# Reordered schedule for the last two half-images: next scores moved ahead of attention and of two output products, with remapped semaphore counts

A Trainium2 kernel in raw Bass, reviewed for correctness before it was run.

## The reference

~~~python
import numpy as np
import jax
import jax.numpy as jnp
def _softmax(x, axis=-1):
    return jax.nn.softmax(x, axis=axis)
def _gelu(x):
    return jax.nn.gelu(x, approximate=True)
def _silu(x):
    return jax.nn.silu(x)
def _sigmoid(x):
    return jax.nn.sigmoid(x)
def _layernorm(x, axis=-1, eps=1e-5):
    m = jnp.mean(x, axis=axis, keepdims=True)
    v = jnp.var(x, axis=axis, keepdims=True)
    return (x - m) / jnp.sqrt(v + eps)
def _scatter_add(tgt, idx, src, axis=0):
    return tgt.at[idx].add(src)
def _segment_sum(src, seg, n):
    return jax.ops.segment_sum(src, seg, n)
kernel_name = 'mk_conv_seq_d1_conv_nchw1024_6e6e71'
def setup_inputs(seed: int = 0):
    np.random.seed(seed)
    _w = jnp.asarray
    def _rec_inputs():
        import jax
        import jax.numpy as jnp
        _gk = jax.random.key(seed)
        x = -0.000125 + 0.9999 * jax.random.normal(jax.random.fold_in(_gk, 1), (32, 1024, 32, 32), jnp.float32)
        return x
    x = _rec_inputs()
    def _L0_conv_setup():
        import jax, jax.numpy as jnp
        import numpy as np
        HPLANES = 256
        def _maxpool2(x):
            B, C, H, W = x.shape
            return x.reshape(B, C, H // 2, 2, W // 2, 2).max(axis=(3, 5))
        key = jax.random.key(seed)
        ks = jax.random.split(key, 5)
        B, C, H, W = (32, 1024, 32, 32)
        hp = HPLANES
        std = 0.01
        return {'x': jax.random.normal(ks[0], (B, C, H, W), jnp.float32), 'theta_w': jax.random.normal(ks[1], (hp, C), jnp.float32) * std, 'theta_b': jnp.zeros((hp,), jnp.float32), 'phi_w': jax.random.normal(ks[2], (hp, C), jnp.float32) * std, 'phi_b': jnp.zeros((hp,), jnp.float32), 'g_w': jax.random.normal(ks[3], (hp, C), jnp.float32) * std, 'g_b': jnp.zeros((hp,), jnp.float32), 'z_w': jax.random.normal(ks[4], (C, hp), jnp.float32) * std, 'z_b': jnp.zeros((C,), jnp.float32)}
    _L0_conv_all = _L0_conv_setup()
    _L0_conv_in = {k: v for k, v in _L0_conv_all.items() if k in ('theta_w', 'theta_b', 'phi_w', 'phi_b', 'g_w', 'g_b', 'z_w', 'z_b', )}
    del _L0_conv_all
    return {
        "x": x,
        "L0_conv_theta_w": _L0_conv_in["theta_w"],
        "L0_conv_theta_b": _L0_conv_in["theta_b"],
        "L0_conv_phi_w": _L0_conv_in["phi_w"],
        "L0_conv_phi_b": _L0_conv_in["phi_b"],
        "L0_conv_g_w": _L0_conv_in["g_w"],
        "L0_conv_g_b": _L0_conv_in["g_b"],
        "L0_conv_z_w": _L0_conv_in["z_w"],
        "L0_conv_z_b": _L0_conv_in["z_b"],
    }
def reference(x, L0_conv_theta_w, L0_conv_theta_b, L0_conv_phi_w, L0_conv_phi_b, L0_conv_g_w, L0_conv_g_b, L0_conv_z_w, L0_conv_z_b):
    import jax
    import jax.numpy as jnp
    def _L0_conv_ref(x, theta_w, theta_b, phi_w, phi_b, g_w, g_b, z_w, z_b):
        import jax, jax.numpy as jnp
        import numpy as np
        HPLANES = 256
        def _maxpool2(x):
            B, C, H, W = x.shape
            return x.reshape(B, C, H // 2, 2, W // 2, 2).max(axis=(3, 5))
        B, C, H, W = x.shape
        hp = theta_w.shape[0]
        q = jnp.einsum('bchw,dc->bdhw', x, theta_w) + theta_b[None, :, None, None]
        q = q.reshape(B, hp, H * W)
        xpool = _maxpool2(x)
        k = jnp.einsum('bchw,dc->bdhw', xpool, phi_w) + phi_b[None, :, None, None]
        k = k.reshape(B, hp, -1)
        v = jnp.einsum('bchw,dc->bdhw', xpool, g_w) + g_b[None, :, None, None]
        v = v.reshape(B, hp, -1)
        qk = jnp.einsum('bdn,bdm->bnm', q, k) * hp ** (-0.5)
        p = jax.nn.softmax(qk, axis=-1)
        vp = jnp.einsum('bdm,bnm->bdn', v, p)
        vp = vp.reshape(B, hp, H, W)
        out = jnp.einsum('bdhw,cd->bchw', vp, z_w) + z_b[None, :, None, None]
        return out + x
    def _gn(v, G=32, eps=1e-5):
        B_, C_, H_, W_ = v.shape
        g = v.reshape(B_, G, C_ // G, H_, W_)
        m = jnp.mean(g, axis=(2, 3, 4), keepdims=True)
        s = jnp.var(g, axis=(2, 3, 4), keepdims=True)
        return ((g - m) / jnp.sqrt(s + eps)).reshape(v.shape)
    def _ln_c(v, eps=1e-6):
        m = jnp.mean(v, axis=1, keepdims=True)
        s = jnp.var(v, axis=1, keepdims=True)
        return (v - m) / jnp.sqrt(s + eps)
    def _ln_t(v, eps=1e-5):
        m = jnp.mean(v, axis=-1, keepdims=True)
        s = jnp.var(v, axis=-1, keepdims=True)
        return (v - m) / jnp.sqrt(s + eps)
    def _to_tokens(v):
        B_, C_, H_, W_ = v.shape
        return v.reshape(B_, C_, H_ * W_).transpose(0, 2, 1)
    def _from_tokens(t, like):
        B_, C_, H_, W_ = like.shape
        return t.transpose(0, 2, 1).reshape(B_, C_, H_, W_)
    x = _L0_conv_ref(x, L0_conv_theta_w, L0_conv_theta_b, L0_conv_phi_w, L0_conv_phi_b, L0_conv_g_w, L0_conv_g_b, L0_conv_z_w, L0_conv_z_b)
    return x
_drawn_inputs = setup_inputs
def setup_inputs(seed=0):
    import zlib
    import numpy as np
    out = dict(_drawn_inputs(seed))
    spreads = {'L0_conv_theta_b': (0.0, 0.8),
     'L0_conv_phi_b': (0.0, 0.8),
     'L0_conv_g_b': (0.0, 0.467),
     'L0_conv_z_b': (0.0, 0.1)}
    factors = {'L0_conv_theta_w': 8.0, 'L0_conv_phi_w': 8.0}
    for name, (base, spread) in spreads.items():
        noise = np.random.default_rng([zlib.crc32(name.encode()), seed]).standard_normal(out[name].shape)
        drawn = base * np.exp(spread * noise) if base else spread * noise
        out[name] = jnp.asarray(drawn.astype(out[name].dtype))
    for name, factor in factors.items():
        out[name] = (out[name] * factor).astype(out[name].dtype)
    return out
~~~

## The kernel before

This version passed the check below.

~~~python
import concourse.bass as bass
from concourse import mybir
from contextlib import ExitStack
P = 128
Q = 32
IMAGES = 32
C = 1024
D = 256
SIDE = 32
N = SIDE * SIDE
M = N // 4
KT = C // P
DT = D // P
MT = M // P
H = N // 2
MH = M // 2
NT = H // P
HALVES = 2 * IMAGES
PERIOD = 2
FIRST = 2
TAIL = 4
TURNS = (HALVES - FIRST - TAIL) // PERIOD
CH = 4
KC = KT // CH
XB = 4
XS = 4
SCALE = float(D) ** -0.5
PIECES = 4
WP = KT * D // PIECES
THETA, PHI, G = range(3)
TH_B, PH_B, G_B, Z_B = 0, DT, 2 * DT, 3 * DT
NB = 3 * DT + KT
HI, LO = 0, 1
PRODUCTS = ((HI, HI), (HI, LO), (LO, HI))
HB = H // 2
TB = KT // 2
A11, A12, S4, A22N, S1, S2, S3 = range(7)
B11, B21, T3, B22, T1, T2, T4 = range(7)
B12 = T3
SPLITS = ((B11, T3), (T1, T4 + 1), (T3, T1))
P1, P2, P6, P5, P7, P3, P4 = range(7)
A_TOP, U_TOP, C11, V_BOT, C22, C12, C21 = range(7)
SUMS = 14
def non_local_block(nc, x, theta_wt, phi_wt, g_wt, z_wt, biases, out):
    f32 = mybir.dt.float32
    f32r = mybir.dt.float32r
    ALU = mybir.AluOpType
    ACT = mybir.ActivationFunctionType
    AX = mybir.AxisListType
    x_v = x.rearrange("b (k p) (j n) -> b j p k n", p=P, j=2)
    out_v = out.rearrange("b (k p) (j n) -> b j p k n", p=P, j=2)
    weights_dram = [w.rearrange("(c k p) d -> c p k d", c=PIECES, p=P) for w in (theta_wt, phi_wt, g_wt)]
    z_dram = z_wt.rearrange("(t p) (c n) -> c t p n", p=P, n=WP)
    with ExitStack() as ctx:
        def sb(name, shape, dt):
            return ctx.enter_context(nc.sbuf_tensor(name, shape, dt))
        def sem(name):
            return ctx.enter_context(nc.semaphore(name))
        theta = [sb(f"theta_{s}", [P, KT, D], f32r) for s in ("hi", "lo")]
        phi = [sb(f"phi_{s}", [P, KT, D], f32r) for s in ("hi", "lo")]
        gw = [sb(f"g_{s}", [P, KT, D], f32r) for s in ("hi", "lo")]
        weights = [theta, phi, gw]
        zw = [sb(f"z_{s}", [P, 7, TB * P], f32r) for s in ("hi", "lo")]
        bias = sb("bias", [P, NB], f32)
        phi_bias = sb("phi_bias", [P, DT], f32)
        xb = [sb(f"x{i}", [P, KC, H], f32) for i in range(XB)]
        xs = [[sb(f"x_split_{s}{i}", [P, KC, H], f32r) for s in ("hi", "lo")] for i in range(XS)]
        x_top = [sb(f"x_top{i}", [P, TB, H], f32) for i in range(2)]
        x_bot = sb("x_bot", [P, TB, H], f32)
        pooled = sb("pooled", [P, KT, MH], f32)
        xp = [sb(f"xp_{s}", [P, KT, M], f32r) for s in ("hi", "lo")]
        q = [sb(f"q_{s}", [P, DT, H], f32r) for s in ("hi", "lo")]
        k = [sb(f"k_{s}", [P, DT, M], f32r) for s in ("hi", "lo")]
        vt = [sb(f"vt_{s}", [P, MT, D], f32r) for s in ("hi", "lo")]
        probs = sb("probs", [P, NT, M], f32)
        negmax = sb("negmax", [P, NT], f32)
        rowsum = sb("rowsum", [P, NT], f32)
        rowinv = sb("rowinv", [P, NT], f32)
        pt_raw = sb("pt_raw", [P, MT, H], f32)
        pt = [sb(f"pt_{s}", [P, MT, H], f32r) for s in ("hi", "lo")]
        att_f = sb("att_f", [P, 8, HB], f32)
        att = [sb(f"att_{s}", [P, 7, HB], f32r) for s in ("hi", "lo")]
        bank = [ctx.enter_context(nc.psum_tensor(f"bank{i}", [P, 512], f32)) for i in range(8)]
        q_bank = bank[0:2]
        s_bank = bank[2:4]
        a_bank = bank[4:6]
        k_bank, v_bank = bank[2], bank[6]
        o_y, o_v, o_x = bank[2:4], bank[4:6], bank[6:8]
        w_loaded = [[sem(f"w_loaded{i}{p}") for p in range(PIECES)] for i in range(len(weights))]
        z_loaded = [sem(f"z_loaded{p}") for p in range(PIECES)]
        bias_loaded = sem("bias_loaded")
        x_loaded = [sem(f"x_loaded{i}") for i in range(XB)]
        top_loaded = [[sem(f"top_loaded{i}{j}") for j in range(2)] for i in range(2)]
        bot_loaded = [sem(f"bot_loaded{j}") for j in range(2)]
        top_stored = [sem(f"top_stored{i}") for i in range(2)]
        bot_stored = [sem(f"bot_stored{j}") for j in range(2)]
        top_ready = sem("top_ready")
        bot_ready = sem("bot_ready")
        w_hi = sem("w_hi")
        w_ready = sem("w_ready")
        z_sum = sem("z_sum")
        z_hi = sem("z_hi")
        z_ready = sem("z_ready")
        phi_bias_ready = sem("phi_bias_ready")
        x_hi = sem("x_hi")
        x_ready = sem("x_ready")
        x_used = sem("x_used")
        pooled_done = sem("pooled_done")
        xp_hi = sem("xp_hi")
        xp_ready = sem("xp_ready")
        q_done = sem("q_done")
        q_hi = sem("q_hi")
        q_ready = sem("q_ready")
        k_done = sem("k_done")
        k_hi = sem("k_hi")
        k_ready = sem("k_ready")
        v_done = sem("v_done")
        v_hi = sem("v_hi")
        v_ready = sem("v_ready")
        s_done = sem("s_done")
        max_ready = sem("max_ready")
        exp_done = sem("exp_done")
        inv_done = sem("inv_done")
        p_ready = sem("p_ready")
        pt_raw_done = sem("pt_raw_done")
        pt_hi = sem("pt_hi")
        pt_ready = sem("pt_ready")
        a_done = sem("a_done")
        att_copied = sem("att_copied")
        t_done = sem("t_done")
        att_hi = sem("att_hi")
        att_ready = sem("att_ready")
        o_done = sem("o_done")
        o_added = sem("o_added")
        def raw(t):
            return t.bitcast(f32)
        def flat(t):
            return t[:, :, :].rearrange("p a b -> p (a b)")
        def piece(i, p, part):
            return flat(weights[i][part])[:, p * WP:(p + 1) * WP]
        def staged(i, p):
            return (x_top[0], x_bot, x_top[1])[i][:, p, :]
        def z_sums(i):
            return flat(att_f)[:, i * WP:(i + 1) * WP]
        def steps(eng, step):
            step(0, 0)
            step(0, 1)
            with eng.Fori(0, TURNS) as turn:
                for s in range(FIRST, FIRST + PERIOD):
                    step(turn, s)
            for s in range(FIRST, FIRST + TAIL):
                step(TURNS, s)
        def exists(turn, s, ahead):
            return not isinstance(turn, int) or PERIOD * turn + s + ahead < HALVES
        def begun(turn, s, least):
            return not isinstance(turn, int) or PERIOD * turn + s >= least
        def upto(turn, s, each, more):
            return turn * (PERIOD * each) + (s * each + more)
        def image_of(turn, s, more=0):
            return turn * (PERIOD // 2) + (s // 2 + more)
        def chunk_loads(turn, s, c):
            return turn * (PERIOD * CH // XB * 16) + 16 * ((CH * s + c) // XB + 1)
        def x_chunk(s, c):
            return xb[(CH * s + c) % XB]
        def x_split(s, c):
            return xs[(CH * s + c) % XS]
        block = ctx.enter_context(nc.Block())
        @block.sync
        def _(sp):
            def load_x(turn, s, c):
                if begun(turn, s, 1):
                    if isinstance(turn, int):
                        sp.wait_ge(pooled_done, upto(turn, s, CH, c + 1 - XB))
                    sp.wait_ge(x_ready, upto(turn, s, CH, c + 1 - XB))
                sp.dma_start(x_chunk(s, c)[:, :, :], x_v[image_of(turn, s), s % 2, :, c * KC:(c + 1) * KC, :]).then_inc(
                    x_loaded[(CH * s + c) % XB], 16)
            def load_weights(i, p):
                sp.dma_start(staged(i, p).rearrange("p (k d) -> p k d", d=D), weights_dram[i][p]).then_inc(w_loaded[i][p], 16)
            def load_top(turn, s):
                if begun(turn, s, 2):
                    sp.wait_ge(top_stored[s % 2], turn * (PERIOD // 2 * 32) + 32 * (s // 2))
                else:
                    sp.wait_ge(w_ready, ((THETA, G)[s] + 1) * PIECES)
                for j in (1, 0):
                    sp.dma_start(x_top[s % 2][:, 2 * j:2 * j + 2, :], x_v[image_of(turn, s), s % 2, :, 2 * j:2 * j + 2, :]).then_inc(
                        top_loaded[s % 2][j], 16)
            def load_bot(turn, s):
                for j in range(2):
                    if begun(turn, s, 1):
                        sp.wait_ge(bot_stored[j], upto(turn, s, 16, 0))
                    else:
                        sp.wait_ge(z_ready, 7)
                    sp.dma_start(x_bot[:, 2 * j:2 * j + 2, :], x_v[image_of(turn, s), s % 2, :, TB + 2 * j:TB + 2 * j + 2, :]).then_inc(
                        bot_loaded[j], 16)
            def store_top(turn, s):
                for j in range(2):
                    sp.wait_ge(o_added, upto(turn, s, SUMS, 2 * C12 + j + 1))
                    sp.dma_start(out_v[image_of(turn, s), s % 2, :, 2 * j:2 * j + 2, :], x_top[s % 2][:, 2 * j:2 * j + 2, :]).then_inc(
                        top_stored[s % 2], 16)
            def store_bot(turn, s):
                for j in range(2):
                    sp.wait_ge(o_added, upto(turn, s, SUMS, 2 * C21 + j + 1))
                    sp.dma_start(out_v[image_of(turn, s), s % 2, :, TB + 2 * j:TB + 2 * j + 2, :], x_bot[:, 2 * j:2 * j + 2, :]).then_inc(
                        bot_stored[j], 16)
            for c in range(CH):
                load_weights(THETA, c)
                load_x(0, 0, c)
            for p in range(PIECES):
                load_weights(PHI, p)
            for c in range(CH):
                load_x(0, 1, c)
            for p in range(PIECES):
                load_weights(G, p)
            sp.wait_ge(w_ready, (PHI + 1) * PIECES)
            for p in range(PIECES):
                sp.dma_start(x_bot[:, p, :], z_dram[p // 2, p % 2]).then_inc(z_loaded[p], 16)
            for c in range(CH):
                load_x(0, 2, c)
            def step(turn, s):
                load_top(turn, s)
                if begun(turn, s, 1):
                    load_bot(turn, s - 1)
                if exists(turn, s, 3):
                    for c in range(CH - 1):
                        load_x(turn, s + 3, c)
                if begun(turn, s, 1):
                    store_top(turn, s - 1)
                if exists(turn, s, 3):
                    load_x(turn, s + 3, CH - 1)
                if begun(turn, s, 1):
                    store_bot(turn, s - 1)
            steps(sp, step)
            last = FIRST + TAIL - 1
            load_bot(TURNS, last)
            store_top(TURNS, last)
            store_bot(TURNS, last)
            for j in range(2):
                sp.wait_ge(top_stored[j], IMAGES * 32)
                sp.wait_ge(bot_stored[j], HALVES * 16)
        @block.scalar
        def _(act):
            act.dma_start(bias[:, :], biases).then_inc(bias_loaded, 16)
            def hi_weights(i, p):
                act.wait_ge(w_loaded[i][p], 16)
                nc.scalar.activation(piece(i, p, HI), staged(i, p), ACT.Copy,
                                     scale=SCALE if i == PHI else 1.0).then_inc(w_hi, 1)
            def hi_x(turn, s, c):
                act.wait_ge(x_loaded[(CH * s + c) % XB], chunk_loads(turn, s, c))
                if begun(turn, s, 1) or c >= XS:
                    act.wait_ge(x_used, upto(turn, s, CH, c + 1 - XS))
                nc.scalar.activation(flat(x_split(s, c)[HI]), flat(x_chunk(s, c)), ACT.Copy).then_inc(x_hi, 1)
            def hi_pooled(turn, s, source):
                act.wait_ge(pooled_done, upto(turn, s, CH, CH))
                nc.scalar.activation(xp[HI][:, :, (s % 2) * MH:(s % 2 + 1) * MH], source, ACT.Copy).then_inc(xp_hi, 1)
            def hi_q(turn, s):
                for m in range(DT):
                    if m < DT - 1:
                        act.wait_ge(q_done, upto(turn, s, DT - 1, m + 1))
                    else:
                        act.wait_ge(x_used, upto(turn, s, CH, CH))
                    nc.scalar.activation(q[HI][:, m, :], q_bank[m][:, :], ACT.Identity,
                                         bias=bias[:, TH_B + m:TH_B + m + 1]).then_inc(q_hi, 1)
            def hi_k(image):
                act.wait_ge(k_done, image + 1)
                for m in range(DT):
                    nc.scalar.activation(k[HI][:, m, :], k_bank[:, m * M:(m + 1) * M], ACT.Identity,
                                         bias=phi_bias[:, m:m + 1]).then_inc(k_hi, 1)
            def hi_v(image):
                act.wait_ge(v_done, image + 1)
                nc.scalar.activation(flat(vt[HI]), v_bank[:, :], ACT.Copy).then_inc(v_hi, 1)
            def copy_att(turn, s):
                for m in range(DT):
                    act.wait_ge(a_done, upto(turn, s, DT, m + 1))
                    nc.scalar.activation(att_f[:, m:m + 3:2, :], a_bank[m][:, :].rearrange("p (j n) -> p j n", n=HB), ACT.Identity,
                                         bias=bias[:, G_B + m:G_B + m + 1]).then_inc(att_copied, 1)
            def hi_att(turn, s, group):
                if group:
                    act.wait_ge(t_done, upto(turn, s, 4, 2 + group))
                else:
                    act.wait_ge(att_copied, upto(turn, s, DT, DT))
                a, b = SPLITS[group]
                nc.scalar.activation(att[HI][:, a:b, :], att_f[:, a:b, :], ACT.Copy).then_inc(att_hi, 1)
            def add_bias(tile, i):
                return nc.scalar.activation(tile, tile, ACT.Identity, bias=bias[:, Z_B + i:Z_B + i + 1])
            def bias_top(turn, s):
                for j in range(2):
                    act.wait_ge(top_loaded[s % 2][j], turn * (PERIOD // 2 * 16) + 16 * (s // 2 + 1))
                    for i in (2 * j, 2 * j + 1):
                        last = add_bias(x_top[s % 2][:, i, :], i)
                    last.then_inc(top_ready, 1)
            def bias_bot(turn, s):
                for j in range(2):
                    act.wait_ge(bot_loaded[j], upto(turn, s, 16, 16))
                    for i in (2 * j, 2 * j + 1):
                        last = add_bias(x_bot[:, i, :], TB + i)
                    last.then_inc(bot_ready, 1)
            def hi_z(i, source, scale=1.0):
                nc.scalar.activation(zw[HI][:, i, :], source, ACT.Copy, scale=scale).then_inc(z_hi, 1)
            for c in range(CH):
                hi_weights(THETA, c)
                hi_x(0, 0, c)
            hi_pooled(0, 0, pooled[:, :, :])
            for p in range(PIECES):
                hi_weights(PHI, p)
            hi_x(0, 1, 0)
            hi_x(0, 1, 1)
            act.wait_ge(bias_loaded, 16)
            hi_q(0, 0)
            hi_x(0, 1, 2)
            hi_x(0, 1, 3)
            hi_pooled(0, 1, pt_raw[:, :, :].rearrange("p a (b n) -> p (a b) n", n=MH))
            for p in range(PIECES):
                hi_weights(G, p)
            act.wait_ge(phi_bias_ready, 1)
            hi_k(0)
            def exps(turn, s):
                for i in range(NT):
                    if i % 2 == 0:
                        act.wait_ge(max_ready, upto(turn, s, 2, i // 2 + 1))
                    nc.scalar.activation(probs[:, i, :], s_bank[i // 2][:, (i % 2) * M:(i % 2 + 1) * M], ACT.Exp,
                                         bias=negmax[:, i:i + 1], accum_out=rowsum[:, i:i + 1]).then_inc(exp_done, 1)
            def normalize(turn, s):
                act.wait_ge(inv_done, upto(turn, s, 1, 1))
                for i in range(NT):
                    nc.scalar.activation(probs[:, i, :], probs[:, i, :], ACT.Copy, scale=rowinv[:, i:i + 1]).then_inc(p_ready, 1)
            def hi_pt(turn, s):
                act.wait_ge(pt_raw_done, upto(turn, s, P // Q, P // Q))
                nc.scalar.activation(flat(pt[HI]), flat(pt_raw), ACT.Copy).then_inc(pt_hi, 1)
            def split_z():
                for i, p in ((A11, 0), (A12, 1), (A22N, 3)):
                    act.wait_ge(z_loaded[p], 16)
                    hi_z(i, x_bot[:, p, :], -1.0 if i == A22N else 1.0)
                for n, i in enumerate((S1, S3, S2, S4)):
                    act.wait_ge(z_sum, n + 1)
                    hi_z(i, z_sums(n))
            def step_even(turn, s):
                more, next_x = exists(turn, s, 1), exists(turn, s, 2)
                behind = begun(turn, s, 1)
                exps(turn, s)
                normalize(turn, s)
                hi_v(image_of(turn, s))
                if behind:
                    hi_att(turn, s - 1, 1)
                    hi_att(turn, s - 1, 2)
                if next_x:
                    hi_x(turn, s + 2, 0)
                if behind:
                    bias_bot(turn, s - 1)
                if next_x:
                    hi_x(turn, s + 2, 1)
                bias_top(turn, s)
                hi_pt(turn, s)
                if not behind:
                    split_z()
                if next_x:
                    hi_x(turn, s + 2, 2)
                if more:
                    hi_q(turn, s + 1)
                if next_x:
                    hi_x(turn, s + 2, 3)
                    hi_pooled(turn, s + 2, pooled[:, :, :])
                if not behind:
                    act.wait_ge(z_ready, 7)
                copy_att(turn, s)
                hi_att(turn, s, 0)
            def step_odd(turn, s):
                more, next_x = exists(turn, s, 1), exists(turn, s, 2)
                exps(turn, s)
                hi_att(turn, s - 1, 1)
                normalize(turn, s)
                hi_att(turn, s - 1, 2)
                if next_x:
                    hi_x(turn, s + 2, 0)
                if next_x:
                    hi_x(turn, s + 2, 1)
                bias_bot(turn, s - 1)
                if next_x:
                    hi_pooled(turn, s + 2, pooled[:, :, :])
                    hi_x(turn, s + 2, 2)
                bias_top(turn, s)
                if more:
                    hi_q(turn, s + 1)
                if next_x:
                    hi_x(turn, s + 2, 3)
                hi_pt(turn, s)
                if more:
                    hi_k(image_of(turn, s, 1))
                copy_att(turn, s)
                hi_att(turn, s, 0)
            def step(turn, s):
                (step_even, step_odd)[s % 2](turn, s)
            steps(act, step)
            last = FIRST + TAIL - 1
            hi_att(TURNS, last, 1)
            hi_att(TURNS, last, 2)
            bias_bot(TURNS, last)
        @block.gpsimd
        def _(pool):
            def lo_x(turn, s, c):
                pool.wait_ge(x_hi, upto(turn, s, CH, c + 1))
                if begun(turn, s, 2):
                    pool.wait_ge(pooled_done, upto(turn, s, CH, c + 1))
                hi, lo = x_split(s, c)
                nc.gpsimd.tensor_tensor(flat(lo), flat(x_chunk(s, c)), raw(flat(hi)), ALU.subtract).then_inc(x_ready, 1)
            def lo_pooled(turn, s):
                ms = slice((s % 2) * MH, (s % 2 + 1) * MH)
                pool.wait_ge(xp_hi, upto(turn, s, 1, 1))
                nc.gpsimd.tensor_tensor(xp[LO][:, :, ms], pooled[:, :, :], raw(xp[HI][:, :, ms]),
                                        ALU.subtract).then_inc(xp_ready, 1)
            def lo_pt(turn, s):
                pool.wait_ge(pt_hi, upto(turn, s, 1, 1))
                nc.gpsimd.tensor_tensor(flat(pt[LO]), flat(pt_raw), raw(flat(pt[HI])), ALU.subtract).then_inc(pt_ready, 1)
            def difference(t, a, b):
                nc.gpsimd.tensor_tensor(att_f[:, t, :], att_f[:, a, :], att_f[:, b, :], ALU.subtract).then_inc(t_done, 1)
            def lo_att(turn, s, group):
                a, b = SPLITS[group]
                pool.wait_ge(att_hi, upto(turn, s, 3, group + 1))
                nc.gpsimd.tensor_tensor(att[LO][:, a:b, :], att_f[:, a:b, :], raw(att[HI][:, a:b, :]),
                                        ALU.subtract).then_inc(att_ready, 1)
            def blocks(turn, s):
                pool.wait_ge(att_copied, upto(turn, s, DT, DT))
                difference(T1, B12, B11)
                pool.wait_ge(t_done, upto(turn, s, 4, 1))
                difference(T2, B22, T1)
                lo_att(turn, s, 0)
                pool.wait_ge(t_done, upto(turn, s, 4, 2))
                difference(T4, T2, B21)
                difference(T3, B22, B12)
            for c in range(CH):
                lo_x(0, 0, c)
            lo_pooled(0, 0)
            for c in range(CH):
                lo_x(0, 1, c)
            def step(turn, s):
                next_x = exists(turn, s, 2)
                if begun(turn, s, 1):
                    lo_att(turn, s - 1, 1)
                    lo_att(turn, s - 1, 2)
                if next_x:
                    lo_x(turn, s + 2, 0)
                    lo_x(turn, s + 2, 1)
                    if s % 2:
                        lo_pooled(turn, s + 2)
                        lo_x(turn, s + 2, 2)
                        lo_x(turn, s + 2, 3)
                lo_pt(turn, s)
                if next_x and s % 2 == 0:
                    lo_x(turn, s + 2, 2)
                    lo_x(turn, s + 2, 3)
                    lo_pooled(turn, s + 2)
                blocks(turn, s)
            steps(pool, step)
            last = FIRST + TAIL - 1
            lo_att(TURNS, last, 1)
            lo_att(TURNS, last, 2)
        @block.vector
        def _(dve):
            def lo_weights(i, p):
                dve.wait_ge(w_hi, i * PIECES + p + 1)
                nc.vector.scalar_tensor_tensor(out=piece(i, p, LO), in0=staged(i, p),
                                               scalar=SCALE if i == PHI else 1.0, in1=raw(piece(i, p, HI)),
                                               op0=ALU.mult, op1=ALU.subtract).then_inc(w_ready, 1)
            def max_pool(turn, s, c, target):
                dve.wait_ge(x_loaded[(CH * s + c) % XB], chunk_loads(turn, s, c))
                squares = x_chunk(s, c)[:, :, :].rearrange("p k (r two w tow) -> p (k r) w two tow", two=2, tow=2, w=SIDE // 2)
                nc.vector.tensor_reduce(flat(target)[:, c * KC * MH:(c + 1) * KC * MH].rearrange("p (r w) -> p r w", w=SIDE // 2),
                                        squares, AX.XY, ALU.max).then_inc(pooled_done, 1)
            def lo_q(turn, s):
                for m in range(DT):
                    dve.wait_ge(q_hi, upto(turn, s, DT, m + 1))
                    nc.vector.scalar_tensor_tensor(out=q[LO][:, m, :], in0=q_bank[m][:, :],
                                                   scalar=bias[:, TH_B + m:TH_B + m + 1], in1=raw(q[HI][:, m, :]),
                                                   op0=ALU.add, op1=ALU.subtract).then_inc(q_ready, 1)
            def lo_k(image):
                dve.wait_ge(k_hi, image * DT + DT)
                for m in range(DT):
                    nc.vector.scalar_tensor_tensor(out=k[LO][:, m, :], in0=k_bank[:, m * M:(m + 1) * M],
                                                   scalar=phi_bias[:, m:m + 1], in1=raw(k[HI][:, m, :]),
                                                   op0=ALU.add, op1=ALU.subtract).then_inc(k_ready, 1)
            def lo_v(image):
                dve.wait_ge(v_hi, image + 1)
                nc.vector.tensor_tensor(flat(vt[LO]), v_bank[:, :], raw(flat(vt[HI])), ALU.subtract).then_inc(v_ready, 1)
            def transpose_probs(turn, s, b):
                if b == 0:
                    dve.wait_ge(p_ready, upto(turn, s, NT, NT))
                for a in range(P // Q):
                    src = probs[a * Q:(a + 1) * Q, :, :].rearrange("p i (t b m) -> p i t b m", t=MT, m=Q)[:, :, :, b, :]
                    dst = pt_raw[b * Q:(b + 1) * Q, :, :].rearrange("p t (i a n) -> p i t a n", i=NT, n=Q)[:, :, :, a, :]
                    last = nc.vector.transpose(dst, src)
                last.then_inc(pt_raw_done, 1)
            def add(turn, s, which):
                group, source, rows, cols = ((P1, o_x, 0, 0), (P6, o_x, 0, 1), (P2, o_y, 0, 0), (P5, o_v, 1, 1),
                                             (P7, o_x, 1, 1), (P3, o_v, 0, 1), (P4, o_x, 1, 0))[which]
                for j in range(2):
                    dve.wait_ge(o_done, upto(turn, s, SUMS, 2 * group + j + 1))
                    if which == A_TOP:
                        dve.wait_ge(top_ready, upto(turn, s, 2, j + 1))
                    elif which == C11:
                        dve.wait_ge(o_added, upto(turn, s, SUMS, 2 * A_TOP + j + 1))
                    elif which == V_BOT:
                        dve.wait_ge(bot_ready, upto(turn, s, 2, j + 1))
                    elif which == C22:
                        dve.wait_ge(o_added, upto(turn, s, SUMS, 2 * V_BOT + j + 1))
                    tiles = (x_bot if rows else x_top[s % 2])[:, 2 * j:2 * j + 2, cols * HB:(cols + 1) * HB]
                    nc.vector.tensor_tensor(tiles, source[j][:, :].rearrange("p (i n) -> p i n", n=HB), tiles,
                                            ALU.add).then_inc(o_added, 1)
            def sum_z():
                def z_block(p):
                    return x_bot[:, p, :]
                for p in range(PIECES):
                    dve.wait_ge(z_loaded[p], 16)
                nc.vector.tensor_tensor(z_sums(0), z_block(2), z_block(3), ALU.add).then_inc(z_sum, 1)
                nc.vector.tensor_tensor(z_sums(1), z_block(0), z_block(2), ALU.subtract).then_inc(z_sum, 1)
                dve.wait_ge(z_sum, 1)
                nc.vector.tensor_tensor(z_sums(2), z_sums(0), z_block(0), ALU.subtract).then_inc(z_sum, 1)
                dve.wait_ge(z_sum, 3)
                nc.vector.tensor_tensor(z_sums(3), z_block(1), z_sums(2), ALU.subtract).then_inc(z_sum, 1)
            def lo_z():
                sources = ((A11, x_bot[:, 0, :]), (A12, x_bot[:, 1, :]), (A22N, x_bot[:, 3, :]),
                           (S1, z_sums(0)), (S3, z_sums(1)), (S2, z_sums(2)), (S4, z_sums(3)))
                for n, (i, source) in enumerate(sources):
                    dve.wait_ge(z_hi, n + 1)
                    nc.vector.scalar_tensor_tensor(out=zw[LO][:, i, :], in0=source, scalar=-1.0 if i == A22N else 1.0,
                                                   in1=raw(zw[HI][:, i, :]), op0=ALU.mult, op1=ALU.subtract).then_inc(z_ready, 1)
            for c in range(CH):
                lo_weights(THETA, c)
                max_pool(0, 0, c, pooled)
            for c in range(CH):
                max_pool(0, 1, c, pt_raw)
            for p in range(PIECES):
                lo_weights(PHI, p)
            dve.wait_ge(xp_hi, 2)
            nc.vector.tensor_tensor(xp[LO][:, :, MH:], pt_raw[:, :, :].rearrange("p a (b n) -> p (a b) n", n=MH),
                                    raw(xp[HI][:, :, MH:]), ALU.subtract).then_inc(xp_ready, 1)
            dve.wait_ge(bias_loaded, 16)
            nc.vector.tensor_scalar(phi_bias[:, :], bias[:, PH_B:PH_B + DT], SCALE, None,
                                    ALU.mult).then_inc(phi_bias_ready, 1)
            lo_q(0, 0)
            for p in range(PIECES):
                lo_weights(G, p)
            dve.wait_ge(phi_bias_ready, 1)
            lo_k(0)
            def max_scores(turn, s):
                for b in range(2):
                    dve.wait_ge(s_done, upto(turn, s, 2, b + 1))
                    nc.vector.tensor_reduce(negmax[:, 2 * b:2 * b + 2], s_bank[b][:, :].rearrange("p (i m) -> p i m", m=M),
                                            AX.X, ALU.max, negate=True).then_inc(max_ready, 1)
            def invert(turn, s):
                dve.wait_ge(exp_done, upto(turn, s, NT, NT))
                nc.vector.reciprocal(rowinv[:, :], rowsum[:, :]).then_inc(inv_done, 1)
            def pool_ahead(turn, s, c):
                if exists(turn, s, 2):
                    if c == 0:
                        dve.wait_ge(xp_ready, upto(turn, s, 1, 2))
                    max_pool(turn, s + 2, c, pooled)
            def step_first(turn, s):
                max_scores(turn, s)
                pool_ahead(turn, s, 0)
                invert(turn, s)
                pool_ahead(turn, s, 1)
                lo_v(image_of(turn, s))
                for b in range(P // Q):
                    transpose_probs(turn, s, b)
                sum_z()
                pool_ahead(turn, s, 2)
                pool_ahead(turn, s, 3)
                lo_z()
                lo_q(turn, s + 1)
            def step_even(turn, s):
                max_scores(turn, s)
                pool_ahead(turn, s, 0)
                invert(turn, s)
                pool_ahead(turn, s, 1)
                lo_v(image_of(turn, s))
                transpose_probs(turn, s, 0)
                transpose_probs(turn, s, 1)
                add(turn, s - 1, A_TOP)
                transpose_probs(turn, s, 2)
                transpose_probs(turn, s, 3)
                add(turn, s - 1, U_TOP)
                add(turn, s - 1, C11)
                pool_ahead(turn, s, 2)
                add(turn, s - 1, V_BOT)
                add(turn, s - 1, C22)
                pool_ahead(turn, s, 3)
                add(turn, s - 1, C12)
                lo_q(turn, s + 1)
                add(turn, s - 1, C21)
            def step_odd(turn, s):
                max_scores(turn, s)
                pool_ahead(turn, s, 0)
                invert(turn, s)
                pool_ahead(turn, s, 1)
                add(turn, s - 1, A_TOP)
                transpose_probs(turn, s, 0)
                pool_ahead(turn, s, 2)
                pool_ahead(turn, s, 3)
                add(turn, s - 1, U_TOP)
                transpose_probs(turn, s, 1)
                add(turn, s - 1, C11)
                add(turn, s - 1, V_BOT)
                transpose_probs(turn, s, 2)
                add(turn, s - 1, C22)
                transpose_probs(turn, s, 3)
                add(turn, s - 1, C12)
                if exists(turn, s, 1):
                    lo_q(turn, s + 1)
                add(turn, s - 1, C21)
                if exists(turn, s, 1):
                    lo_k(image_of(turn, s, 1))
            def step(turn, s):
                if not begun(turn, s, 1):
                    step_first(turn, s)
                else:
                    (step_even, step_odd)[s % 2](turn, s)
            steps(dve, step)
            last = FIRST + TAIL - 1
            for which in range(7):
                add(TURNS, last, which)
        @block.tensor
        def _(pe):
            def product(dst, stationary, moving, start, stop, reopens=False):
                for n, (a, b) in enumerate(PRODUCTS):
                    last = nc.tensor.matmul(dst, stationary(a), moving(b), start=start and n == 0,
                                            stop=stop and n == len(PRODUCTS) - 1, skip_group_check=reopens)
                return last
            def project_q(turn, s, c):
                if not exists(turn, s, 0):
                    return
                pe.wait_ge(x_ready, upto(turn, s, CH, c + 1))
                for m in range(DT):
                    for i in range(KC):
                        kt = c * KC + i
                        last = product(q_bank[m][:, :], lambda a: theta[a][:, kt, m * P:(m + 1) * P],
                                       lambda b: x_split(s, c)[b][:, i, :], kt == 0, kt == KT - 1)
                    if c == CH - 1 and m < DT - 1:
                        last.then_inc(q_done, 1)
                last.then_inc(x_used, 1)
            def project_k():
                for m in range(DT):
                    for kt in range(KT):
                        last = product(k_bank[:, m * M:(m + 1) * M], lambda a: phi[a][:, kt, m * P:(m + 1) * P],
                                       lambda b: xp[b][:, kt, :], kt == 0, kt == KT - 1)
                last.then_inc(k_done, 1)
            def project_v():
                for m in range(MT):
                    for kt in range(KT):
                        last = product(v_bank[:, m * D:(m + 1) * D], lambda a: xp[a][:, kt, m * P:(m + 1) * P],
                                       lambda b: gw[b][:, kt, :], kt == 0, kt == KT - 1)
                last.then_inc(v_done, 1)
            def scores(turn, s):
                pe.wait_ge(k_ready, image_of(turn, s, 1) * DT)
                pe.wait_ge(q_ready, upto(turn, s, DT, DT))
                for i in range(NT):
                    for m in range(DT):
                        last = product(s_bank[i // 2][:, (i % 2) * M:(i % 2 + 1) * M],
                                       lambda a: q[a][:, m, i * P:(i + 1) * P], lambda b: k[b][:, m, :],
                                       m == 0, m == DT - 1)
                    if i % 2:
                        last.then_inc(s_done, 1)
            def attend(turn, s):
                pe.wait_ge(v_ready, image_of(turn, s, 1))
                pe.wait_ge(pt_ready, upto(turn, s, 1, 1))
                for m in range(DT):
                    if begun(turn, s, 1):
                        pe.wait_ge(o_added, upto(turn, s - 1, SUMS, 2 * C12 + m + 1))
                    for mt in range(MT):
                        last = product(a_bank[m][:, :], lambda a: vt[a][:, mt, m * P:(m + 1) * P],
                                       lambda b: pt[b][:, mt, :], mt == 0, mt == MT - 1)
                    last.then_inc(a_done, 1)
            def project_out(turn, s, group):
                if not begun(turn, s, 0):
                    return
                zi, bi, banks, opens = ((A11, B11, o_x, True), (A12, B21, o_y, True), (S2, T2, o_x, False),
                                        (S1, T1, o_v, True), (S3, T3, o_x, False), (S4, B22, o_v, False),
                                        (A22N, T4, o_x, False))[group]
                reads = (None, None, A_TOP, None, U_TOP, V_BOT, C22)[group]
                if group == P1:
                    pe.wait_ge(att_ready, upto(turn, s, 3, 1))
                elif group == P6:
                    pe.wait_ge(att_ready, upto(turn, s, 3, 2))
                elif group == P7:
                    pe.wait_ge(att_ready, upto(turn, s, 3, 3))
                for j in range(2):
                    if reads is not None:
                        pe.wait_ge(o_added, upto(turn, s, SUMS, 2 * reads + j + 1))
                    for i in (2 * j, 2 * j + 1):
                        last = product(banks[j][:, (i % 2) * HB:(i % 2 + 1) * HB], lambda a: zw[a][:, zi, i * P:(i + 1) * P],
                                       lambda b: att[b][:, bi, :], opens and i % 2 == 0, True, True)
                    last.then_inc(o_done, 1)
            for c in range(CH):
                pe.wait_ge(w_ready, THETA * PIECES + c + 1)
                project_q(0, 0, c)
            pe.wait_ge(w_ready, (PHI + 1) * PIECES)
            pe.wait_ge(xp_ready, 2)
            project_k()
            pe.wait_ge(w_ready, (G + 1) * PIECES)
            project_v()
            def step(turn, s):
                scores(turn, s)
                if begun(turn, s, 2):
                    pe.wait_ge(o_added, upto(turn, s - 1, SUMS, 0))
                if s % 2 == 0 and begun(turn, s, 1):
                    project_v()
                project_q(turn, s + 1, 0)
                if s % 2 == 0:
                    pe.wait_ge(v_ready, image_of(turn, s, 1))
                elif not begun(turn, s, 2):
                    pe.wait_ge(z_ready, 7)
                project_out(turn, s - 1, P1)
                project_q(turn, s + 1, 1)
                pe.wait_ge(exp_done, upto(turn, s, NT, NT))
                project_out(turn, s - 1, P2)
                project_out(turn, s - 1, P6)
                project_q(turn, s + 1, 2)
                project_out(turn, s - 1, P5)
                project_out(turn, s - 1, P7)
                project_q(turn, s + 1, 3)
                project_out(turn, s - 1, P3)
                project_out(turn, s - 1, P4)
                if s % 2 and exists(turn, s, 1):
                    pe.wait_ge(xp_ready, upto(turn, s, 1, 3))
                    pe.wait_ge(o_added, upto(turn, s - 1, SUMS, 2 * C11 + 1))
                    project_k()
                attend(turn, s)
            steps(pe, step)
            last = FIRST + TAIL - 1
            pe.wait_ge(o_added, upto(TURNS, last, SUMS, 0))
            for group in range(7):
                project_out(TURNS, last, group)
def kernel(x, L0_conv_theta_w, L0_conv_theta_b, L0_conv_phi_w, L0_conv_phi_b, L0_conv_g_w, L0_conv_g_b,
           L0_conv_z_w, L0_conv_z_b):
    import numpy as np
    import concourse.bacc as bacc
    from concourse.bass_utils import run_bass_kernel_spmd
    def columns(b):
        return np.asarray(b).reshape(-1, P).T
    x = np.asarray(x)
    arrays = {
        "x": np.ascontiguousarray(x.reshape(IMAGES, C, N)),
        "theta_wt": np.ascontiguousarray(np.asarray(L0_conv_theta_w).T),
        "phi_wt": np.ascontiguousarray(np.asarray(L0_conv_phi_w).T),
        "g_wt": np.ascontiguousarray(np.asarray(L0_conv_g_w).T),
        "z_wt": np.ascontiguousarray(np.asarray(L0_conv_z_w).T),
        "biases": np.ascontiguousarray(np.concatenate(
            [columns(L0_conv_theta_b), columns(L0_conv_phi_b), columns(L0_conv_g_b), columns(L0_conv_z_b)], axis=1)),
    }
    nc = bacc.Bacc("TRN2", target_bir_lowering=False, num_devices=1, dynamic_dma_scratch_size=1024)
    f32 = mybir.dt.float32
    args = [nc.dram_tensor(name, a.shape, f32, kind="ExternalInput").ap() for name, a in arrays.items()]
    out = nc.dram_tensor("out", (IMAGES, C, N), f32, kind="ExternalOutput").ap()
    non_local_block(nc, *args, out)
    result = run_bass_kernel_spmd(nc, [arrays], core_ids=[0])
    return result.results[0]["out"].reshape(x.shape)
~~~

## The change

The change shortens the drain at the end of the kernel. In half 62 the TensorEngine computes the scores of half 63 before it attends half 62, so that softmax of the last half overlaps attention and the remaining output products. To free banks in time, half 61 runs P3 before P7, adds C12 before C22, and leaves P7 and P4 until after `attend`. `products_done` and `sums_added` translate the counts for that one half, and each of the scalar, vector and tensor engines gets its own `step_last_but_one` and `step_last`.

~~~diff
--- before.py
+++ after.py
@@ -155,8 +155,18 @@
         def begun(turn, s, least):
             return not isinstance(turn, int) or PERIOD * turn + s >= least
         def upto(turn, s, each, more):
             return turn * (PERIOD * each) + (s * each + more)
+        def is_last(turn, s, more=0):
+            return isinstance(turn, int) and PERIOD * turn + s == HALVES - 1 - more
+        def products_done(turn, s, group, j):
+            if is_last(turn, s, 2):
+                group = {P7: P3, P3: P7}.get(group, group)
+            return upto(turn, s, SUMS, 2 * group + j + 1)
+        def sums_added(turn, s, which, j):
+            if is_last(turn, s, 2):
+                which = {C22: C12, C12: C22}.get(which, which)
+            return upto(turn, s, SUMS, 2 * which + j + 1)
         def image_of(turn, s, more=0):
             return turn * (PERIOD // 2) + (s // 2 + more)
         def chunk_loads(turn, s, c):
             return turn * (PERIOD * CH // XB * 16) + 16 * ((CH * s + c) // XB + 1)
@@ -193,14 +203,14 @@
                     sp.dma_start(x_bot[:, 2 * j:2 * j + 2, :], x_v[image_of(turn, s), s % 2, :, TB + 2 * j:TB + 2 * j + 2, :]).then_inc(
                         bot_loaded[j], 16)
             def store_top(turn, s):
                 for j in range(2):
-                    sp.wait_ge(o_added, upto(turn, s, SUMS, 2 * C12 + j + 1))
+                    sp.wait_ge(o_added, sums_added(turn, s, C12, j))
                     sp.dma_start(out_v[image_of(turn, s), s % 2, :, 2 * j:2 * j + 2, :], x_top[s % 2][:, 2 * j:2 * j + 2, :]).then_inc(
                         top_stored[s % 2], 16)
             def store_bot(turn, s):
                 for j in range(2):
-                    sp.wait_ge(o_added, upto(turn, s, SUMS, 2 * C21 + j + 1))
+                    sp.wait_ge(o_added, sums_added(turn, s, C21, j))
                     sp.dma_start(out_v[image_of(turn, s), s % 2, :, TB + 2 * j:TB + 2 * j + 2, :], x_bot[:, 2 * j:2 * j + 2, :]).then_inc(
                         bot_stored[j], 16)
             for c in range(CH):
                 load_weights(THETA, c)
@@ -362,8 +372,30 @@
                 if not behind:
                     act.wait_ge(z_ready, 7)
                 copy_att(turn, s)
                 hi_att(turn, s, 0)
+            def step_last_but_one(turn, s):
+                exps(turn, s)
+                normalize(turn, s)
+                hi_v(image_of(turn, s))
+                hi_att(turn, s - 1, 1)
+                hi_att(turn, s - 1, 2)
+                bias_bot(turn, s - 1)
+                bias_top(turn, s)
+                hi_pt(turn, s)
+                hi_q(turn, s + 1)
+                exps(turn, s + 1)
+                copy_att(turn, s)
+            def step_last(turn, s):
+                normalize(turn, s)
+                hi_att(turn, s - 1, 0)
+                hi_att(turn, s - 1, 1)
+                hi_att(turn, s - 1, 2)
+                bias_bot(turn, s - 1)
+                bias_top(turn, s)
+                hi_pt(turn, s)
+                copy_att(turn, s)
+                hi_att(turn, s, 0)
             def step_odd(turn, s):
                 more, next_x = exists(turn, s, 1), exists(turn, s, 2)
                 exps(turn, s)
                 hi_att(turn, s - 1, 1)
@@ -387,8 +419,12 @@
                     hi_k(image_of(turn, s, 1))
                 copy_att(turn, s)
                 hi_att(turn, s, 0)
             def step(turn, s):
+                if is_last(turn, s, 1):
+                    return step_last_but_one(turn, s)
+                if is_last(turn, s):
+                    return step_last(turn, s)
                 (step_even, step_odd)[s % 2](turn, s)
             steps(act, step)
             last = FIRST + TAIL - 1
             hi_att(TURNS, last, 1)
@@ -482,8 +518,10 @@
                 nc.vector.tensor_tensor(flat(vt[LO]), v_bank[:, :], raw(flat(vt[HI])), ALU.subtract).then_inc(v_ready, 1)
             def transpose_probs(turn, s, b):
                 if b == 0:
                     dve.wait_ge(p_ready, upto(turn, s, NT, NT))
+                    if is_last(turn, s):
+                        dve.wait_ge(pt_ready, upto(turn, s, 1, 0))
                 for a in range(P // Q):
                     src = probs[a * Q:(a + 1) * Q, :, :].rearrange("p i (t b m) -> p i t b m", t=MT, m=Q)[:, :, :, b, :]
                     dst = pt_raw[b * Q:(b + 1) * Q, :, :].rearrange("p t (i a n) -> p i t a n", i=NT, n=Q)[:, :, :, a, :]
                     last = nc.vector.transpose(dst, src)
@@ -491,17 +529,17 @@
             def add(turn, s, which):
                 group, source, rows, cols = ((P1, o_x, 0, 0), (P6, o_x, 0, 1), (P2, o_y, 0, 0), (P5, o_v, 1, 1),
                                              (P7, o_x, 1, 1), (P3, o_v, 0, 1), (P4, o_x, 1, 0))[which]
                 for j in range(2):
-                    dve.wait_ge(o_done, upto(turn, s, SUMS, 2 * group + j + 1))
+                    dve.wait_ge(o_done, products_done(turn, s, group, j))
                     if which == A_TOP:
                         dve.wait_ge(top_ready, upto(turn, s, 2, j + 1))
                     elif which == C11:
-                        dve.wait_ge(o_added, upto(turn, s, SUMS, 2 * A_TOP + j + 1))
+                        dve.wait_ge(o_added, sums_added(turn, s, A_TOP, j))
                     elif which == V_BOT:
                         dve.wait_ge(bot_ready, upto(turn, s, 2, j + 1))
                     elif which == C22:
-                        dve.wait_ge(o_added, upto(turn, s, SUMS, 2 * V_BOT + j + 1))
+                        dve.wait_ge(o_added, sums_added(turn, s, V_BOT, j))
                     tiles = (x_bot if rows else x_top[s % 2])[:, 2 * j:2 * j + 2, cols * HB:(cols + 1) * HB]
                     nc.vector.tensor_tensor(tiles, source[j][:, :].rearrange("p (i n) -> p i n", n=HB), tiles,
                                             ALU.add).then_inc(o_added, 1)
             def sum_z():
@@ -585,8 +623,38 @@
                 pool_ahead(turn, s, 3)
                 add(turn, s - 1, C12)
                 lo_q(turn, s + 1)
                 add(turn, s - 1, C21)
+            def step_last_but_one(turn, s):
+                max_scores(turn, s)
+                invert(turn, s)
+                lo_v(image_of(turn, s))
+                transpose_probs(turn, s, 0)
+                transpose_probs(turn, s, 1)
+                add(turn, s - 1, A_TOP)
+                transpose_probs(turn, s, 2)
+                transpose_probs(turn, s, 3)
+                add(turn, s - 1, U_TOP)
+                add(turn, s - 1, C11)
+                add(turn, s - 1, V_BOT)
+                lo_q(turn, s + 1)
+                add(turn, s - 1, C12)
+                max_scores(turn, s + 1)
+            def step_last(turn, s):
+                invert(turn, s)
+                add(turn, s - 2, C22)
+                add(turn, s - 2, C21)
+                transpose_probs(turn, s, 0)
+                add(turn, s - 1, A_TOP)
+                transpose_probs(turn, s, 1)
+                add(turn, s - 1, U_TOP)
+                transpose_probs(turn, s, 2)
+                add(turn, s - 1, C11)
+                add(turn, s - 1, V_BOT)
+                transpose_probs(turn, s, 3)
+                add(turn, s - 1, C22)
+                add(turn, s - 1, C12)
+                add(turn, s - 1, C21)
             def step_odd(turn, s):
                 max_scores(turn, s)
                 pool_ahead(turn, s, 0)
                 invert(turn, s)
@@ -608,8 +676,12 @@
                 add(turn, s - 1, C21)
                 if exists(turn, s, 1):
                     lo_k(image_of(turn, s, 1))
             def step(turn, s):
+                if is_last(turn, s, 1):
+                    return step_last_but_one(turn, s)
+                if is_last(turn, s):
+                    return step_last(turn, s)
                 if not begun(turn, s, 1):
                     step_first(turn, s)
                 else:
                     (step_even, step_odd)[s % 2](turn, s)
@@ -662,9 +734,9 @@
                 pe.wait_ge(v_ready, image_of(turn, s, 1))
                 pe.wait_ge(pt_ready, upto(turn, s, 1, 1))
                 for m in range(DT):
                     if begun(turn, s, 1):
-                        pe.wait_ge(o_added, upto(turn, s - 1, SUMS, 2 * C12 + m + 1))
+                        pe.wait_ge(o_added, sums_added(turn, s - 1, C12, m))
                     for mt in range(MT):
                         last = product(a_bank[m][:, :], lambda a: vt[a][:, mt, m * P:(m + 1) * P],
                                        lambda b: pt[b][:, mt, :], mt == 0, mt == MT - 1)
                     last.then_inc(a_done, 1)
@@ -682,9 +754,9 @@
                 elif group == P7:
                     pe.wait_ge(att_ready, upto(turn, s, 3, 3))
                 for j in range(2):
                     if reads is not None:
-                        pe.wait_ge(o_added, upto(turn, s, SUMS, 2 * reads + j + 1))
+                        pe.wait_ge(o_added, sums_added(turn, s, reads, j))
                     for i in (2 * j, 2 * j + 1):
                         last = product(banks[j][:, (i % 2) * HB:(i % 2 + 1) * HB], lambda a: zw[a][:, zi, i * P:(i + 1) * P],
                                        lambda b: att[b][:, bi, :], opens and i % 2 == 0, True, True)
                     last.then_inc(o_done, 1)
@@ -695,9 +767,39 @@
             pe.wait_ge(xp_ready, 2)
             project_k()
             pe.wait_ge(w_ready, (G + 1) * PIECES)
             project_v()
+            def step_last_but_one(turn, s):
+                scores(turn, s)
+                pe.wait_ge(o_added, upto(turn, s - 1, SUMS, 0))
+                project_v()
+                project_q(turn, s + 1, 0)
+                pe.wait_ge(v_ready, image_of(turn, s, 1))
+                project_out(turn, s - 1, P1)
+                project_q(turn, s + 1, 1)
+                pe.wait_ge(exp_done, upto(turn, s, NT, NT))
+                project_out(turn, s - 1, P2)
+                project_out(turn, s - 1, P6)
+                project_q(turn, s + 1, 2)
+                project_out(turn, s - 1, P5)
+                project_q(turn, s + 1, 3)
+                project_out(turn, s - 1, P3)
+                pe.wait_ge(o_added, sums_added(turn, s - 1, C11, 1))
+                scores(turn, s + 1)
+                attend(turn, s)
+                project_out(turn, s - 1, P7)
+                project_out(turn, s - 1, P4)
+            def step_last(turn, s):
+                pe.wait_ge(o_added, upto(turn, s - 1, SUMS, 0))
+                pe.wait_ge(exp_done, upto(turn, s, NT, NT))
+                for group in range(7):
+                    project_out(turn, s - 1, group)
+                attend(turn, s)
             def step(turn, s):
+                if is_last(turn, s, 1):
+                    return step_last_but_one(turn, s)
+                if is_last(turn, s):
+                    return step_last(turn, s)
                 scores(turn, s)
                 if begun(turn, s, 2):
                     pe.wait_ge(o_added, upto(turn, s - 1, SUMS, 0))
                 if s % 2 == 0 and begun(turn, s, 1):
~~~

## The check

The check is the build for the chip, then a run in the instruction-level simulator with its race detector on. The run must end, and the outputs must be finite and agree with the reference within bounds. The ways it can end:

A. it passes
B. a data race: two accesses to the same memory (SBUF, PSUM or DRAM) that nothing orders, a PSUM bank conflict among them
C. a semaphore race: a wait that different increments can meet, or an increment or clear that is not ordered with a wait and can change what the wait sees
D. deadlock or hang: instructions wait on each other for ever, whether the build finds the cycle, the simulator stops, or the run times out
E. NaN or inf turns up in an output or on the way
F. wrong values: finite, but they differ from the reference by more than the check allows
G. a read of memory that was never written or still holds another tile's data, or an access out of bounds
H. the build refuses the kernel: no space, an operand or instruction that the hardware rules do not allow, or a check of the builder such as low-precision accumulation
I. the chip stops the program with an error

## The review, before the run

Numbering: `TURNS` is 29, so the tail covers halves 60 to 63. `is_last(.., 1)` is half 62, and `is_last(.., 2)` applied to `s - 1` or `s - 2` is half 61. Inside `Fori`, `turn` is not an int, so the loop is unchanged.

**Counts for half 61.**
- PE issues P1, P2, P6, P5, P3, P7, P4, so the swap of P7 and P3 in `products_done` is right.
- DVE adds A_TOP, U_TOP, C11, V_BOT, C12 in step 62, then C22 and C21 in step 63. The swap in `sums_added` matches.
- `store_top`, `store_bot`, `attend` and P4's wait on C22 all go through the helper.
- 14 sums are still made, so `upto(turn, s - 1, SUMS, 0)` = 62*14 in `step_last` is reachable.

**PSUM.**
- `scores(63)` overwrites banks 2 and 3. The exps of 62 are covered by the `exp_done` wait before P2, and C11(61) by `sums_added(turn, s - 1, C11, 1)`. Safe.
- `attend(62)` overwrites banks 4 and 5 after C12(61). Safe.
- P2(62) writes banks 2 and 3 after `exp_done` of 63. Safe.
- P7(61) and P4(61) accumulate in banks 6 and 7, which nobody else takes before P1(62). Safe.

**SBUF softmax buffers.**
- `probs`: exps(63) follow `max_ready`, which follows the transposes of 62. Safe.
- `rowsum` and `negmax`: closed by `inv_done` and `exp_done`. Safe.
- `pt_raw`: closed by the new `pt_ready` wait at 63. Safe.
- `pt`: hi_pt(63) follows copy_att(62), which waits for `a_done`. Safe.
- `att_f`: `attend(62)` waits for lo_pt(62), which follows lo_att(61, 2) on Pool. Ordered, provided Pool completes in order.

**Deadlock.** P4(61) waits for C22(61), which DVE reaches after invert(63). That needs exps(63) and scores(63), both ahead of P4 on their engines. bias_bot(62) waits for the store of C21(61), which needs only P4(61). No cycle found.

**`att`, the least trusted place.** There is one copy, `att[HI]` and `att[LO]`, with seven blocks. In the old order every product of half s-1 preceded `attend(s)` on PE. The chain `a_done` → `copy_att` → `hi_att(s, *)` therefore protected the reads of `att`.

Now PE runs `attend(turn, s)`, then `project_out(turn, s - 1, P7)`, then `project_out(turn, s - 1, P4)`. P7(61) reads `att[b][:, T3, :]` (block 2) and P4(61) reads `att[b][:, T4, :]` (block 6). Both come after the `a_done` increments of 62.

On ACT, `step_last` runs normalize(63), then `hi_att(turn, s - 1, 0)`, `1`, `2`. Group 1 writes blocks 4 to 6, which include T4. Group 2 writes blocks 2 and 3, which include T3. Their waits are:
- normalize: `inv_done` at 64, from DVE's first instruction of `step_last`, before C22(61);
- group 0: `att_copied`, which comes from `a_done` of 62;
- groups 1 and 2: `t_done` at 251 and 252, from Pool's `blocks(62)`, which depend only on `att_copied` and `att_hi`.

None of these follows P7(61) or P4(61). The `o_done` increments of those products reach DVE's C22 and C21. ACT first sees that through the store and reload of `x_bot` in `bias_bot(62)`, which comes after all three `hi_att` calls. Pool's `lo_att(62, 1)` and `lo_att(62, 2)` write the same blocks of `att[LO]`, equally unguarded.

By timing, the Pool differences and lo_att(62, 0) probably delay group 1 past P4(61), so the numbers may come out right. No semaphore guarantees it. This is an unordered read on PE against writes on ACT and Pool, which a race detector should report.

**Other.** The products, shapes and dtypes are unchanged, and the DVE-added tiles are the same regions. No new semaphore and no new tile appears.

Chances: A 9%, B 84%, C 2%, D 2%, E 0%, F 2%, G 0%, H 1%, I 0%.

Forecast: B

## The result

The version failed with a data race.

~~~text
RaceCondition: Single-core race (core 0)
READ(att_lo) without proper synchronization with prior op WRITE(att_lo) which is Pool instruction #820, but this READ is only synchronized with Pool instructions through #819.
Prior Instruction I-1215 :  PL TensorTensor wait:S[att_hi]>=186 out=[dt.float32r@att_lo_set+512:[[1792, 128], [1, 512]]] in=[dt.float32@att_f_set+512:[[2048, 128], [1, 512]], dt.float32@att_hi_set+512:[[1792, 128], [1, 512]]] op=AluOpType.subtract  update:S[att_ready]++1
Current Instruction I-3747 :  PE Matmult out=[dt.float32@bank4_set:[[512, 128], [1, 256]]] in=[dt.float32r@att_lo_set+768:[[1792, 128], [1, 256]], dt.float32r@z_hi_set+1024:[[3584, 128], [1, 128]]] start_tensor_calc=False stop_tensor_calc=False tile_size=(128, 128) tile_position=(0, 0) 
~~~

## The repair

A later version passed the same check. Against the failing version:

~~~diff
--- before.py
+++ after.py
@@ -388,6 +388,7 @@
             def step_last(turn, s):
                 normalize(turn, s)
                 hi_att(turn, s - 1, 0)
+                act.wait_ge(o_done, upto(turn, s - 1, SUMS, 0))
                 hi_att(turn, s - 1, 1)
                 hi_att(turn, s - 1, 2)
                 bias_bot(turn, s - 1)
@@ -751,7 +752,7 @@
                     pe.wait_ge(att_ready, upto(turn, s, 3, 1))
                 elif group == P6:
                     pe.wait_ge(att_ready, upto(turn, s, 3, 2))
-                elif group == P7:
+                elif group == P7 or group == P3 and is_last(turn, s, 2):
                     pe.wait_ge(att_ready, upto(turn, s, 3, 3))
                 for j in range(2):
                     if reads is not None:
~~~

## Which parts matter

Each of these was run through the same check:

- only the part of the repair at lines 391 to 391 (from `hi_att(turn, s - 1, 1)`) of the failing version: failed with a data race, as before
- only the part of the repair at lines 754 to 754 (from `elif group == P7:`) of the failing version: failed with a data race ("RaceCondition: Single-core race (core 0) / WRITE(att_hi) without proper synchronization with prior op READ(att_hi) which is PE instruction #13644, but this WRITE is only synchronized with PE instructions through #13620. / Prior Instruction I-3831 :  PE Matmult out=[dt.float32@bank7_set+256:[[512, 128], [1, 256]]] in=[dt.float32r@att_hi_set+1536:[[1792, 128], [1, 256]], dt.float32r@z_lo_set+1920:[[3584, 128], [1, 128]]] start_tensor_calc=False stop_tensor_calc=True tile_size=(128, 128) tile_position=(0, 0)  update:S[o_done]++1")

## Why

**The reported race.** The reading instruction is a matmul into `bank4` with `att_lo` at offset 768 and `z_hi` at offset 1024. `att` has blocks of `HB` = 256, so 768 is block 3, `B22`. `zw` has blocks of `TB * P` = 512, so 1024 is block 2, `S4`. `(S4, B22, o_v, False)` is P3, and bank 4 is `o_v[0]`, so this is its first output block.

The writing Pool instruction waits for `att_hi` >= 186 = 3*61 + 3 and writes offset 512, length 512, which is blocks 2 and 3. That is `lo_att` of group 2 (`SPLITS[2]` = `(T3, T1)`) for half 61.

`project_out` waits for `att_ready` in three places: P1 for 3s+1, P6 for 3s+2, and `elif group == P7:` for 3s+3. Before the change PE issued P7 ahead of P3, so P7's wait also protected P3's read of `B22`, which belongs to the same group as P7's `T3`.

The new `step_last_but_one` on PE issues P1, P2, P6, P5, P3, then `scores` and `attend`, and only then P7. For half 61, P3 therefore runs with PE having waited only for `att_ready` >= 185. That is the preceding Pool instruction, `lo_att` of group 1, which agrees with "only synchronized with Pool instructions through #819" against #820.

P3's other wait, on V_BOT, leads through `bot_ready` to ACT after `hi_att(turn, s - 1, 2)`. That orders the read of `att[HI]` but says nothing about Pool. This is why the message names `att_lo`.

**The second race.** With only the P3 wait added, the run failed on `att_hi`. The prior read is a matmul into bank 7 with `att_hi` at 1536 (block 6, `T4`) and `z_lo` at 1920 (block 3, `A22N`, plus 3*128). It carries the `o_done` update, so it is the last product of P4.

The writer is not printed, but group 1 is the only `hi_att` call that covers block 6. In `step_last` on ACT, `hi_att(turn, s - 1, 1)` for half 62 waits for `t_done`, which leads back only to `attend` of half 62. P7 and P4 of half 61 now come after that `attend`.

The numbers fit. P7 and P4 have 12 matmuls each, and 13644 - 24 = 13620, which is the last matmul of `attend` if waits are not counted.

**The repair.** `elif group == P7 or group == P3 and is_last(turn, s, 2):` puts the wait for 186 also before the first reader of group 2 in half 61. It cures the first race, because the semaphore is incremented by the Pool write itself.

`act.wait_ge(o_done, upto(turn, s - 1, SUMS, 0))` waits for 62*14 = 868, which is every product through P4 of half 61. It then orders the ACT writes of groups 1 and 2. It also covers Pool's writes to `att[LO]`, because `lo_att` waits for `att_hi` increments that come after it. Group 0 needs no such wait: it writes blocks 0 and 1, while P7 and P4 read blocks 2 and 6.

The new wait closes no cycle. P4 of half 61 needs C22, which DVE reaches after `invert` of half 63, and the exps that feed it stand earlier on ACT.

Both parts are needed. The ACT wait alone failed with a data race as before, and the P3 wait alone exposed the `att_hi` race. Both lines add real ordering rather than silence the check.

**Not settled.** No run shows whether either race would have changed the output values.

## On a chip

Yes, it could do harm: P3 could read low parts of `B22` left from the previous half, and P7 or P4 could read blocks already overwritten for the next half, giving wrong sums. The Trainium skill's architecture page says engines run in parallel and unsynchronised access to the same memory is a real hazard; how often the timing would go wrong is not shown.

## The review in hindsight

The letter was right, and the buffer named as least trusted, `att`, was the right one. The race it worked out, ACT and Pool writes of half 62 against P7 and P4 of half 61, is real. The run with only the P3 wait reported exactly that read of `T4`, and the repair's `o_done` wait closes it. The deciding step was to ask what the old position of `attend` had been protecting.

It missed the race that was reported first. The nearest step was "PE issues P1, P2, P6, P5, P3, P7, P4, so the swap of P7 and P3 in `products_done` is right." That is right about the counts; no step checked the `att_ready` waits that moved with the products.

`project_out` shows the gap: the wait for `upto(turn, s, 3, 3)` stands only under `elif group == P7:`. P3 reads `B22`, block 3, which `SPLITS[2]` puts in that same third group. Listing each product's `att` block beside the last `att_ready` wait before it would have shown P3 with only 3s+2.

## What to carry to other kernels

When instructions on one engine are reordered, list for each one the waits it inherited from instructions that used to stand before it; a wait placed at the first reader protects later readers only while that order holds. Look in both directions: a read moved earlier may lose its wait on the producer, and a read moved later may lose the chain that held back the next overwrite. Correct semaphore totals settle neither question. Where high and low parts are written by different engines, trace each writer separately, since a chain to one need not order the other.
